# A change to a kernel

A Trainium2 kernel in Tile. Each change is traced through the code before it is run; then its result is given, and at the end why.

## The inputs

From the reference program:

~~~python
kernel_name = 'mk_cond_seq_d1_seqx_r2_8b4419'
_drawn_inputs = setup_inputs
def setup_inputs(seed: int=0):
    np.random.seed(seed)
    _w = jnp.asarray
    def _rec_inputs():
        import jax
        import jax.numpy as jnp
        _rk = jax.random.key(seed)
        x = -0.0003929 + 0.9999 * jax.random.normal(jax.random.fold_in(_rk, 1), (4, 1024, 512), jnp.float32)
        _lenS = 1024 - jax.random.randint(jax.random.fold_in(_rk, 7), (4,), 0, max(1, 1024 // 4) + 1, jnp.int32)
        _lenS2 = 1024 - jax.random.randint(jax.random.fold_in(_rk, 8), (4,), 0, max(1, 1024 // 4) + 1, jnp.int32)
        cond_256 = -0.0209273 + 1.04763 * jax.random.normal(jax.random.fold_in(_rk, 11), (4, 128), jnp.float32)
        return (x, cond_256)
    x, cond_256 = _rec_inputs()
    def _L0_cond_setup():
        import jax, jax.numpy as jnp
        import numpy as np
        EPS = 1e-06
        def act_quant(x):
            scale = 127.0 / jnp.clip(jnp.max(jnp.abs(x), axis=-1, keepdims=True), 1e-05, None)
            return jnp.clip(jnp.round(x * scale), -128.0, 127.0) / scale
        def weight_quant(w):
            scale = 1.0 / jnp.clip(jnp.mean(jnp.abs(w)), 1e-05, None)
            return jnp.clip(jnp.round(w * scale), -1.0, 1.0) / scale
        key = jax.random.key(seed)
        k0, k1, k2, k3, k4 = jax.random.split(key, 5)
        B, S, D, FF, C = (4, 2048, 512, 2048, 128)
        return {'x': jax.random.normal(k0, (B, S, D), jnp.float32), 'cond': jax.random.normal(k1, (B, C), jnp.float32), 'norm_w': jax.random.normal(k2, (D, C), jnp.float32) * 0.02, 'up_w': jax.random.normal(k3, (2 * FF, D), jnp.float32) * 0.02, 'down_w': jax.random.normal(k4, (D, FF), jnp.float32) * 0.02}
    _L0_cond_all = _L0_cond_setup()
    _L0_cond_in = {k: v for k, v in _L0_cond_all.items() if k in ('norm_w', 'up_w', 'down_w')}
    del _L0_cond_all
    return {'x': x, 'cond_256': cond_256, 'L0_cond_norm_w': _L0_cond_in['norm_w'], 'L0_cond_up_w': _L0_cond_in['up_w'], 'L0_cond_down_w': _L0_cond_in['down_w']}
def setup_inputs(seed=0):
    import zlib
    import numpy as np
    out = dict(_drawn_inputs(seed))
    spreads = {}
    factors = {}
    for name, (base, spread) in spreads.items():
        noise = np.random.default_rng([zlib.crc32(name.encode()), seed]).standard_normal(out[name].shape)
        drawn = base * np.exp(spread * noise) if base else spread * noise
        out[name] = jnp.asarray(drawn.astype(out[name].dtype))
    for name, factor in factors.items():
        out[name] = (out[name] * factor).astype(out[name].dtype)
    return out
~~~

## The kernel

This version passes the check below. Parts that the changes do not touch are left out, as marked.

~~~python
from contextlib import ExitStack
import concourse.bass as bass
import concourse.tile as tile
from concourse import bass_isa, mybir
from concourse.masks import make_identity
from concourse._compat import with_exitstack
F32 = mybir.dt.float32
F16 = mybir.dt.float16
BF16 = mybir.dt.bfloat16
I32 = mybir.dt.int32
AF = mybir.ActivationFunctionType
ALU = mybir.AluOpType
AX = mybir.AxisListType
PSUM = bass.MemoryType.PSUM
P = 128
EXPONENT = 0x7F800000
MAGIC = 1.5 * 2.0**23
EPS = 1e-6
W_UP = 2.0**12
X_UP = 2.0**8
C_ALL = 7
SX = {0: 0, 1: 1, 4: 2, 5: 3, 6: 4}
SY = {3: 0, 2: 1}
@with_exitstack
def glu_quant_kernel(
    ctx: ExitStack,
    tc: tile.TileContext,
    x: bass.AP,
    cond: bass.AP,
    norm_w: bass.AP,
    up_w: bass.AP,
    down_w: bass.AP,
    out: bass.AP,
):
    nc = tc.nc
    PE, ACT, DVE, POOL, SP = nc.tensor, nc.scalar, nc.vector, nc.gpsimd, nc.sync
    B, S, D = x.shape
    C = cond.shape[1]
    FF = down_w.shape[1]
    TOK = 512
    HALF = D // 2
    NA = TOK // P
    NK = D // P
    NJ = FF // P
    xf = x.flatten_outer_dims()
    of = out.flatten_outer_dims()
    xv = xf.rearrange("(b h a r) d -> b a r h d", b=B, h=2, a=NA)
    G = P // B
    cpool = ctx.enter_context(tc.tile_pool(name="const", bufs=1))
    sm = ctx.enter_context(tc.tile_pool(name="small", bufs=2))
    wpool = ctx.enter_context(tc.tile_pool(name="work", bufs=2))
    psum = ctx.enter_context(tc.tile_pool(name="psum", bufs=2, space=PSUM))
    ident = cpool.tile([P, P], F32, name="ident")
    make_identity(nc, ident)
    neghalf = cpool.tile([P, 4], F32, name="neghalf")
    DVE.memset(neghalf, -0.5)
    one = cpool.tile([P, 1], F32, name="one")
    DVE.memset(one, 1.0)
    ones = one.to_broadcast([P, P])
    R = cpool.tile([P, 2, NA * 2048], F32, name="R")
    M_AT = NA * C_ALL * HALF
    NSLOT = NJ + 2
    H = cpool.tile([P, NSLOT, 2, TOK], F32, name="H")
    wd = cpool.tile([P, NJ, D], BF16, name="wd")
    SXY = cpool.tile([P, 2, 7, 2, HALF], F16, name="SXY")
    s_dram = tc.dram_tile([NJ, P, 7 * 2 * HALF], F16, name="s_dram")
    rows_dram = tc.dram_tile([P, D], F32, name="rows_dram")
    def t_view(b):
        v = R[:, b % 2].bitcast(F16)[:, : NA * C_ALL * 2 * HALF]
        return v.rearrange("p (a c l k t) -> p a c l k t", a=NA, c=C_ALL, l=2, k=2)
    def q_view(b):
        v = R[:, b % 2].bitcast(BF16)
        return v.rearrange("p (h j t) -> p h j t", h=2, j=NJ)
    def m_view(b, h):
        return R[:, b % 2, M_AT + TOK * h : M_AT + TOK * (h + 1)]
    XP = R[:, 0, 0:4096].bitcast(F16)
    XP = XP.rearrange("p (l k t) -> p l k t", l=2, k=NK)
    S_more = R[:, 0, 4096 : 4096 + 7 * HALF].bitcast(F16).rearrange(
        "p (c w f) -> p c w f", c=7, w=2
    )
    A21 = R[:, 0, 6144 : 6144 + 768].bitcast(F16).rearrange("p (n w f) -> p n w f", n=3, w=2)
    def s_tile(g):
        if g >= NJ:
            return SXY[:, (g + 1) % 2]
        return S_more if g % 3 == 2 else SXY[:, g % 3]
    def h_slots(g, n=1):
        s = g % NSLOT
        return H[:, s : s + n]
    def pow2_floor(t):
        ti = t.bitcast(I32)
        DVE.tensor_scalar(ti, ti, EXPONENT, None, ALU.bitwise_and)
    def bank(tag, bufs, shape=None, name=None):
        return psum.tile(shape or [P, TOK], F32, name=name or tag, tag=tag, bufs=bufs)
    def po_bank(name, shape=None):
        return bank("po", 3, shape, name)
    condT = cpool.tile([P, B], F32, name="condT")
    scT = cpool.tile([P, NK, B], F32, name="scT")
    dx = cpool.tile([P, B], F32, name="dx")
    ux = cpool.tile([P, B], F32, name="ux")
    nw = R[:, 1, 0:512].rearrange("p (k c) -> p k c", k=NK)
    nwT = R[:, 1, 512:1024]
    cg = R[:, 1, 1024:1152].rearrange("p (b o) -> p b o", b=B)
    junk = R[:, 1, 2048:4096].rearrange("p (n d) -> p n d", d=D)
    cn = sm.tile([B, C], F32, name="cn", bufs=1)
    def cond_load():
        SP.dma_start(out=nw, in_=norm_w.rearrange("(k p) c -> p k c", p=P))
        ACT.dma_start(out=cn, in_=cond)
    def cond_prep():
        pc = bank("E", 2, [P, B], "pc")
        PE.transpose(pc, cn, ident[:B, :B])
        DVE.tensor_copy(condT, pc)
        pt = bank("E", 2, [P, D], "pt")
        for k in range(NK):
            PE.transpose(pt[:, k * P : (k + 1) * P], nw[:, k, :], ident)
        DVE.tensor_copy(nwT, pt)
        pq = bank("A", 2, [P, NK, B], "pq")
        for k in range(NK):
            PE.matmul(pq[:, k, :], nwT[:, k * P : (k + 1) * P], condT, start=True, stop=True)
        DVE.tensor_scalar(scT, pq, 1.0, None, ALU.add)
    def cond_range():
        mx = sm.tile([P, B], F32, name="mx", bufs=1)
        DVE.tensor_reduce(
            mx, scT.rearrange("p k b -> p b k"), AX.X, ALU.max, apply_absolute_value=True
        )
        pm = bank("A", 2, [B, P], "pm")
        PE.transpose(pm, mx, ident)
        d4 = sm.tile([B, 1], F32, name="d4", bufs=1)
        DVE.tensor_reduce(d4, pm, AX.X, ALU.max)
        DVE.tensor_scalar(d4, d4, 1e-30, None, ALU.max)
        pow2_floor(d4)
        dg = sm.tile([B, B], F32, name="dg", bufs=1)
        DVE.tensor_scalar(dg, ident[:B, :B], d4, 1.0 / X_UP, ALU.mult, ALU.mult)
        pd = bank("A", 2, [P, B], "pd")
        PE.matmul(pd, ones[:B, :], dg, start=True, stop=True)
        DVE.tensor_copy(dx, pd)
        DVE.reciprocal(ux, dx)
        DVE.tensor_scalar(scT[:, :, 0], scT[:, :, 0], ux[:, 0:1], None, ALU.mult)
    def cond_rows():
        DVE.tensor_copy(cg, condT.rearrange("p (b o) -> p b o", o=1).to_broadcast([P, B, G]))
        pq = po_bank("pq_rows")
        PE.matmul(pq, cg.rearrange("p b o -> p (b o)"), nwT, start=True, stop=True)
        rows = junk[:, 0]
        DVE.tensor_scalar(rows, pq, 1.0, None, ALU.add)
        SP.dma_start(out=rows_dram, in_=rows)
    def cond_load_scale(b):
        sc = wpool.tile([P, D], F32, name=f"sc_{b}", tag="sc", bufs=1)
        for n in range(P // G):
            SP.dma_start(out=sc[n * G : (n + 1) * G, :], in_=rows_dram[b * G : (b + 1) * G, :])
        return sc
    def cond_bring(b, sc):
        DVE.tensor_scalar(sc, sc, ux[:, b : b + 1], None, ALU.mult)
    sw = cpool.tile([P, NJ, 2], F32, name="sw")
    sg0 = sm.tile([P, NJ, 2], F32, name="sg_0", tag="sg")
    up_v = up_w.rearrange("(t j p) d -> j p t d", t=2, p=P)
    W_SLOT = {1: 12, 2: 13, 0: 14}
    iv = {}
    pw = {}
    def wn(j):
        return H[:, W_SLOT[j % 3]]
    def wf(j):
        return H[:, 15 + j % 2].rearrange("p t (n f) -> p (t n) f", n=2)
    sf = H[:, 17].rearrange("p t (n f) -> p (t n) f", n=2)
    def w_load(j):
        for t in (1, 0):
            SP.dma_start(out=wn(j)[:, t], in_=up_v[j][:, t])
    def w_range(j):
        am = sm.tile([P, 2], F32, name=f"wam_{j}", tag="wam")
        DVE.tensor_reduce(am, wn(j), AX.X, ALU.max, apply_absolute_value=True)
        DVE.tensor_scalar(am, am, 1e-30, None, ALU.max)
        pow2_floor(am)
        DVE.tensor_scalar(sw[:, j, :], am, 1.0 / W_UP, None, ALU.mult)
        iv[j] = sm.tile([P, 2], F32, name=f"iv_{j}", tag="iv", bufs=3)
        DVE.reciprocal(iv[j], sw[:, j, :])
        DVE.tensor_scalar(sg0[:, j, :], sw[:, j, :], dx[:, 0:1], None, ALU.mult)
    def w_scale(j):
        for t in (1, 0):
            w = wn(j)[:, t]
            POOL.tensor_scalar(w, w, iv[j][:, t : t + 1], 1.0, ALU.mult, ALU.mult)
    def w_turn(j, banks=None):
        pw[j] = banks or [po_bank(f"pw_{j}_{t}") for t in (1, 0)]
        for n, t in enumerate((1, 0)):
            for k in range(NK):
                PE.transpose(
                    pw[j][n][:, k * P : (k + 1) * P], wn(j)[:, t, k * P : (k + 1) * P], ident
                )
    def a_parts(j):
        s = s_tile(j)
        return s[:, 0:2], A21[:, j % 3], s[:, 5]
    def w_high(j):
        gate, a21, a22 = a_parts(j)
        g, v = (p.rearrange("p (n f) -> p n f", n=2) for p in pw[j])
        ACT.copy(gate[:, :, 0], g)
        ACT.copy(a21[:, 0], v[:, 0])
        ACT.copy(a22[:, 0], v[:, 1])
    def w_low(j):
        gate, a21, a22 = a_parts(j)
        g, v = (p.rearrange("p (n f) -> p n f", n=2) for p in pw[j])
        DVE.tensor_tensor(gate[:, :, 1], g, gate[:, :, 0], ALU.subtract)
        DVE.tensor_tensor(a21[:, 1], v[:, 0], a21[:, 0], ALU.subtract)
        DVE.tensor_tensor(a22[:, 1], v[:, 1], a22[:, 0], ALU.subtract)
    def w_evac(j):
        for n in range(2):
            ACT.copy(wf(j)[:, 2 * n : 2 * n + 2].rearrange("p n f -> p (n f)"), pw[j][n])
    def s_sums(j):
        a11, a12, a21, a22 = (wf(j)[:, n] for n in range(4))
        POOL.tensor_tensor(sf[:, 0], a21, a22, ALU.add)
        POOL.tensor_tensor(sf[:, 2], a11, a21, ALU.subtract)
        POOL.tensor_tensor(sf[:, 1], sf[:, 0], a11, ALU.subtract)
        POOL.tensor_tensor(sf[:, 3], a12, sf[:, 1], ALU.subtract)
    def s_parts(j):
        s = s_tile(j)
        return (s[:, 2:5], sf[:, 0:3]), (s[:, 6:7], sf[:, 3:4])
    def s_high(j):
        for s, f in s_parts(j):
            ACT.copy(s[:, :, 0], f)
    def s_low(j, eng):
        for s, f in s_parts(j):
            eng.tensor_tensor(s[:, :, 1], f, s[:, :, 0], ALU.subtract)
    def s_spill(j):
        SP.dma_start(out=s_dram[j], in_=s_tile(j).rearrange("p c w f -> p (c w f)"))
    CUT = 5 * 2 * HALF
    def s_load_x(g):
        s = s_tile(g)[:, 0:5].rearrange("p c w f -> p (c w f)")
        SP.dma_start(out=s, in_=s_dram[g % NJ, :, :CUT])
    def s_load_y(g):
        s = s_tile(g)[:, 5:7].rearrange("p c w f -> p (c w f)")
        SP.dma_start(out=s, in_=s_dram[g % NJ, :, CUT:])
    wmean = cpool.tile([P, 1], F32, name="wmean")
    wsc = cpool.tile([P, 1], F32, name="wsc")
    wsum = cpool.tile([P, 2 * NK], F32, name="wsum")
    HF = FF // 2
    ND = 2 * NK
    def d_part(n):
        return R[:, 1, n * HF : (n + 1) * HF]
    def d_load(n):
        c, u = n // 2, n % 2
        SP.dma_start(out=d_part(n), in_=down_w[c * P : (c + 1) * P, u * HF : (u + 1) * HF])
    def d_sum(n):
        jk = wpool.tile([P, HF], BF16, name=f"djk_{n}", tag="gm", bufs=1)
        ACT.activation(jk, d_part(n), AF.Abs, accum_out=wsum[:, n : n + 1])
    def d_total():
        part = sm.tile([P, 1], F32, name="wpart", bufs=1)
        DVE.tensor_reduce(part, wsum, AX.X, ALU.add)
        pm = po_bank("pmean", [P, 1])
        PE.matmul(pm, ones, part, start=True, stop=True)
        DVE.tensor_scalar(wmean, pm, 1.0 / (D * FF), 1e-5, ALU.mult, ALU.max)
        DVE.reciprocal(wsc, wmean)
    def d_round(n):
        dn = d_part(n)
        DVE.tensor_scalar(dn, dn, wsc, 1.0, ALU.mult, ALU.min)
        DVE.tensor_scalar(dn, dn, -1.0, MAGIC, ALU.max, ALU.add)
    def d_put(n):
        c, u = n // 2, n % 2
        tn = wpool.tile([P, HF], BF16, name=f"tn_{n}", tag="gm", bufs=1)
        ACT.activation(tn, d_part(n), AF.Copy, bias=-MAGIC)
        SP.dma_start_transpose(wd[:, u * NJ // 2 : (u + 1) * NJ // 2, c * P : (c + 1) * P], tn)
    def rsqrt(ssq, rs):
        DVE.tensor_scalar(ssq, ssq, 1.0 / D, EPS, ALU.mult, ALU.add)
        POOL.tensor_tensor(rs, ssq, neghalf[:, : rs.shape[-1]], ALU.pow)
    class Tokens:
        def __init__(self, b, a, at=None, nx_at=None):
            self.b, self.a = b, a
            if at is None:
                self.xn = wpool.tile([P, 2, D], F32, name=f"xn_{b}_{a}", tag="xn", bufs=1)
                self.xt = wpool.tile([P, 4, HALF], F32, name=f"xt_{b}_{a}", tag="xt", bufs=1)
            else:
                v = h_slots(at, 2)
                self.xn = v[:, 0]
                self.xt = v[:, 1].rearrange("p h (n d) -> p (h n) d", n=2)
            self.nx_at = nx_at
        def load(self):
            SP.dma_start(out=self.xn, in_=xv[self.b, self.a])
        def norm(self):
            b, a = self.b, self.a
            jk = self.xt.rearrange("p (h n) d -> p h (n d)", h=2)
            ssq = sm.tile([P, 2], F32, name=f"ssq_{b}_{a}", tag="ssq")
            self.rs = sm.tile([P, 2], F32, name=f"rs_{b}_{a}", tag="rs")
            for h in range(2):
                ACT.activation(
                    jk[:, h], self.xn[:, h], AF.Square, accum_out=ssq[:, h : h + 1]
                )
            rsqrt(ssq, self.rs)
        def scale(self, sc):
            xn, xt = self.xn, self.xt
            for h in range(2):
                if self.b == 1:
                    r = self.rs[:, h : h + 1]
                    DVE.scalar_tensor_tensor(xn[:, h], xn[:, h], r, sc, ALU.mult, ALU.mult)
                    continue
                ACT.activation(xn[:, h], xn[:, h], AF.Copy, scale=self.rs[:, h : h + 1])
                POOL.tensor_tensor(xn[:, h], xn[:, h], sc, ALU.mult)
            if self.b > 1:
                self.sums()
        def sums(self):
            xn, xt = self.xn, self.xt
            b11, b21 = xn[:, 0, :HALF], xn[:, 0, HALF:]
            b12, b22 = xn[:, 1, :HALF], xn[:, 1, HALF:]
            POOL.tensor_tensor(xt[:, 3], b22, b12, ALU.subtract)
            POOL.tensor_tensor(xt[:, 1], b12, b11, ALU.subtract)
            POOL.tensor_tensor(xt[:, 2], xt[:, 3], b11, ALU.add)
            POOL.tensor_tensor(xt[:, 0], b21, xt[:, 2], ALU.subtract)
        def parts(self):
            nx = self.nx
            return [
                (nx[:, 0:2], self.xn[:, 0].rearrange("p (c d) -> p c d", c=2)),
                (nx[:, 2:3], self.xn[:, 1:2, HALF:]),
                (nx[:, 3:7], self.xt),
            ]
        def high(self):
            if self.nx_at is None:
                self.nx = wpool.tile(
                    [P, C_ALL, 2, HALF], F16, name=f"nx_{self.b}_{self.a}", tag="nx", bufs=1
                )
            else:
                v = h_slots(self.nx_at, 2).bitcast(F16).rearrange("p s h t -> p (s h t)")
                self.nx = v[:, : C_ALL * 2 * HALF].rearrange(
                    "p (c l d) -> p c l d", c=C_ALL, l=2
                )
            for n, f in self.parts():
                ACT.copy(n[:, :, 0], f)
        def low(self, eng):
            for n, f in self.parts():
                eng.tensor_tensor(n[:, :, 1], f, n[:, :, 0], ALU.subtract)
        def turn(self):
            SP.dma_start_transpose(
                t_view(self.b)[:, self.a].rearrange("p c l k t -> p (c l k) t"),
                self.nx.rearrange("p c l d -> p (c l d)"),
            )
    TERMS = [(w, 1 - w, k) for w in (1, 0) for k in range(2)] + [(0, 0, k) for k in range(2)]
    def product(c, g, ps, start, stop):
        s = s_tile(g)[:, SX[c] if c in SX else 5 + SY[c]]
        s = s.rearrange("p w (k f) -> p w k f", k=2)
        tv = t_view(g // NJ)
        o = ps.rearrange("p (a t) -> p a t", t=P)
        for n, (w, l, k) in enumerate(TERMS):
            PE.matmul(
                o, s[:, w, k, :], tv[:, :, c, l, k, :],
                start=start and n == 0, stop=stop and n == len(TERMS) - 1,
                skip_group_check=True,
            )
    def plain(j, t, h, ps):
        gate, a21, a22 = a_parts(j)
        a = [gate[:, 0], gate[:, 1]] if t else [a21, a22]
        a = [v.rearrange("p w (k f) -> p w k f", k=2) for v in a]
        terms = [(w, 1 - w, k) for k in range(NK) for w in (1, 0)]
        high = [(0, 0, k) for k in range(NK)]
        terms = high + terms if j == 0 else terms + high
        for n, (w, l, k) in enumerate(terms):
            PE.matmul(
                ps, a[k // 2][:, w, k % 2, :], XP[:, l, k, h * TOK : (h + 1) * TOK],
                start=n == 0, stop=n == len(terms) - 1,
            )
    sg = {0: sg0}
    def gains(b):
        sg[b] = sm.tile([P, NJ, 2], F32, name=f"sg_{b}", tag="sg")
        DVE.tensor_scalar(sg[b], sw, dx[:, b : b + 1], None, ALU.mult)
    def gain(g, t):
        return sg[g // NJ][:, g % NJ, t : t + 1]
    def h_half(g, h):
        return h_slots(g)[:, 0, h]
    def nothing():
        pass
    def plain_half(j, h, between=nothing):
        pg = bank("A", 2, name=f"pg_{j}_{h}") if h else bank("B", 1, name=f"pg_{j}_{h}")
        plain(j, 1, h, pg)
        t1 = wpool.tile([P, TOK], F32, name=f"g_{j}_{h}", tag="t1")
        ACT.activation(t1, pg, AF.Gelu, scale=gain(j, 1))
        between()
        pv = bank("E", 2, name=f"pv_{j}_{h}")
        plain(j, 0, h, pv)
        DVE.scalar_tensor_tensor(h_half(j, h), pv, gain(j, 0), t1, ALU.mult, ALU.mult)
    live = {}
    def slot(g, x=nothing, y=nothing, z=nothing, middle=nothing, late=nothing):
        up = g < B * NJ
        prev = live.pop(g - 1, None)
        if up:
            cur = live[g] = {}
            cur["A"] = bank("A", 2, name=f"A_{g}")
            product(0, g, cur["A"], True, True)
            pb = bank("B", 1, name=f"B_{g}")
            ACT.copy(pb, cur["A"])
            cur["E"] = bank("E", 2, name=f"E_{g}")
            product(4, g, cur["E"], True, True)
            cur["v"] = wpool.tile([P, TOK], F32, name=f"v_{g}", tag="v")
            ACT.copy(cur["v"], cur["E"])
            product(1, g, pb, False, True)
            cur["t1"] = wpool.tile([P, TOK], F32, name=f"t1_{g}", tag="t1")
            ACT.activation(cur["t1"], pb, AF.Gelu, scale=gain(g, 1))
        if prev:
            product(3, g - 1, prev["A"], False, True)
            DVE.scalar_tensor_tensor(
                h_half(g - 1, 0), prev["A"], gain(g - 1, 0), prev["t1"], ALU.mult, ALU.mult
            )
        x()
        if up:
            product(5, g, cur["A"], False, True)
            cur["t2"] = wpool.tile([P, TOK], F32, name=f"t2_{g}", tag="t2")
# ... lines 398 to 413 left out
    def pair_max(b, i, h):
        v = h_slots(b * NJ + 2 * i, 2)[:, :, h].rearrange("p j t -> p t j")
        m = m_view(b, h)
        if i == 0:
            return [lambda: DVE.tensor_reduce(m, v, AX.X, ALU.max, apply_absolute_value=True)]
        gm = []
        def largest():
            gm.append(wpool.tile([P, TOK], F32, name=f"gm_{b}_{i}_{h}", tag="gm", bufs=1))
            DVE.tensor_reduce(gm[0], v, AX.X, ALU.max, apply_absolute_value=True)
        return [largest, lambda: DVE.tensor_tensor(m, m, gm[0], ALU.max)]
    ready = sm.tile([P, 1], F32, name="ready", bufs=1)
    DVE.memset(ready, 0.0)
    def get_ready():
        POOL.partition_all_reduce(ready, ready, P, bass_isa.ReduceOp.max)
    def am_tile(b):
        return wpool.tile([P, 2 * TOK], F32, name=f"am_{b}", tag="am", bufs=1)
    def token_max(b, h, am):
        c = slice(h * TOK, (h + 1) * TOK)
        POOL.partition_all_reduce(am[:, c], m_view(b, h), P, bass_isa.ReduceOp.max)
    def token_scale(h, am):
        c = slice(h * TOK, (h + 1) * TOK)
        yield 0.5, lambda: DVE.tensor_scalar(
            am[:, c], am[:, c], 1e-5, 1.0 / 127.0, ALU.max, ALU.mult
        )
        def part(n):
            c = slice(n * P, (n + 1) * P)
            return lambda: DVE.reciprocal(am[:, c], am[:, c])
        for n in range(h * NA, (h + 1) * NA):
            yield 0.9, part(n)
    def token_undo(am, dq, h, pd=None):
        n = slice(h * NA, (h + 1) * NA)
        if pd is None:
            pd = po_bank(f"pdq_{h}", [P, NA])
        for a in range(NA):
            c = (h * NA + a) * P
            PE.matmul(
                pd[:, a : a + 1], am[0:1, c : c + P], one[0:1, :], start=True, stop=True
            )
        DVE.reciprocal(dq[:, n], pd)
        DVE.tensor_scalar(dq[:, n], dq[:, n], wmean, None, ALU.mult)
    def grid_of(b, i, h):
        return h_slots(b * NJ + 2 * i, 2)[:, :, h], q_view(b)[:, h, 2 * i : 2 * i + 2]
    def quant_scale(b, i, h, s):
        v, _ = grid_of(b, i, h)
        r = s[:, h * TOK : (h + 1) * TOK].rearrange("p (o t) -> p o t", o=1)
        DVE.tensor_tensor(v, v, r.to_broadcast([P, 2, TOK]), ALU.mult)
    def quant_round(b, i, h):
        v, q = grid_of(b, i, h)
        DVE.tensor_scalar(q, v, MAGIC, MAGIC, ALU.add, ALU.subtract)
    def quant_up(b, i, h):
        v, _ = grid_of(b, i, h)
        ACT.activation(v, v, AF.Copy, bias=MAGIC)
    def quant_down(b, i, h):
        v, q = grid_of(b, i, h)
        ACT.activation(q, v, AF.Copy, bias=-MAGIC)
    def rows_of(b, h, a):
        r = b * S + h * TOK + a * P
        return slice(r, r + P)
    def down_load(b, h, a):
        xr = wpool.tile([P, D], F32, name=f"xr_{b}_{h}_{a}", tag="xr")
        SP.dma_start(out=xr, in_=xf[rows_of(b, h, a), :])
        return xr
    def down_mm(b, h, a, po, js):
        q = q_view(b)
        for j in js:
            PE.matmul(
                po, q[:, h, j, a * P : (a + 1) * P], wd[:, j, :],
                start=j == 0, stop=j == NJ - 1,
            )
    def down_end(b, h, a, po, xr, dq):
        n = h * NA + a
        DVE.scalar_tensor_tensor(xr, po, dq[:, n : n + 1], xr, ALU.mult, ALU.add)
        SP.dma_start(out=of[rows_of(b, h, a), :], in_=xr)
    start_t = sm.tile([P, 1], F32, name="start_t", bufs=1)
    ACT.activation(start_t, neghalf[:, 0:1], AF.Gelu)
    X0 = H[:, 4:8].rearrange("p s h d -> p (s h) d")
    def first_load(h):
        for i in range(2):
            n = 4 * h + 2 * i
            SP.dma_start(
                out=X0[:, n : n + 2],
                in_=xf[n * P : (n + 2) * P, :].rearrange("(s p) d -> p s d", p=P),
            )
    ssq0 = sm.tile([P, 8], F32, name="ssq0", bufs=1)
    rs0 = sm.tile([P, 8], F32, name="rs0", bufs=1)
    def first_sums(n):
        ACT.activation(junk[:, n % 4], X0[:, n], AF.Square, accum_out=ssq0[:, n : n + 1])
        DVE.scalar_tensor_tensor(
            junk[:, (n + 1) % 4], X0[:, n + 1], 1.0, X0[:, n + 1], ALU.mult, ALU.mult,
            accum_out=ssq0[:, n + 1 : n + 2],
        )
    def first_norm(n):
        rsqrt(ssq0[:, n : n + 2], rs0[:, n : n + 2])
    def first_scale(n):
        ACT.activation(X0[:, n], X0[:, n], AF.Copy, scale=rs0[:, n : n + 1])
        POOL.tensor_scalar(
            X0[:, n + 1], X0[:, n + 1], rs0[:, n + 1 : n + 2], 1.0, ALU.mult, ALU.mult
        )
    def first_turn(h, pts):
        for k in range(NK):
            for n in range(NA):
                PE.transpose(
                    pts[k][:, n * P : (n + 1) * P], X0[:, 4 * h + n, k * P : (k + 1) * P], ident
                )
    def first_split(h, k, pt):
        c = slice(h * TOK, (h + 1) * TOK)
        hi = XP[:, 0, k, c]
        ACT.activation(hi, pt, AF.Copy, scale=scT[:, k, 0:1])
        DVE.scalar_tensor_tensor(XP[:, 1, k, c], pt, scT[:, k, 0:1], hi, ALU.mult, ALU.subtract)
    first_load(0)
    cond_load()
    w_load(0)
    first_load(1)
    w_load(1)
    w_load(2)
    cond_prep()
    for n in (0, 2):
        first_sums(n)
        first_norm(n)
    cond_range()
    for n in (0, 2):
        first_scale(n)
    pts = [po_bank(f"ptx_0_{k}") for k in range(3)] + [bank("B", 1, name="ptx_0_3")]
    first_turn(0, pts)
    w_range(0)
    w_scale(0)
    w_turn(0, [bank("E", 2, name=f"pw_0_{t}") for t in (1, 0)])
    for k in range(NK):
        first_split(0, k, pts[k])
        if k == 1:
            w_high(0)
    w_low(0)
    for n in (4, 6):
        first_sums(n)
        first_norm(n)
    for n in (4, 6):
        first_scale(n)
    w_range(1)
    w_scale(1)
    def first_slots():
        pts = [po_bank(f"ptx_1_{k}") for k in range(3)] + [bank("B", 1, name="ptx_1_3")]
        first_turn(1, pts)
        w_evac(0)
        for k in range(NK):
            first_split(1, k, pts[k])
        w_turn(1)
        w_high(1)
        w_low(1)
        w_evac(1)
        w_range(2)
        w_scale(2)
        cond_rows()
    D_LOAD = {0: (4, 5), 1: (6, 7), 2: (0, 1), 3: (2, 3)}
    D_SUM = {1: (4, 5), 2: (6, 7), 3: (0, 1), 4: (2, 3)}
    D_ROUND = {5 + n: n for n in range(ND)}
    PAIRS = {3: [(0, 0), (0, 1)], 4: [(1, 0), (1, 1)], 14: [(6, 0), (6, 1)]}
    for n in range(8):
        PAIRS[6 + n] = [(2 + n // 2, n % 2)]
    TOKENS = {6: 0, 8: 1, 10: 2, 12: 3}
    toks = {}
    def first_batch(j, sc):
        if j == 0:
            w_load(3)
        elif j + 4 < NJ:
            w_load(j + 4)
        for n in D_LOAD.get(j, ()):
            d_load(n)
        if j in TOKENS:
            t = toks[j] = toks[j + 1] = Tokens(1, TOKENS[j])
            t.load()
        if j - 2 in TOKENS:
            toks[j - 2].turn()
        t = toks.get(j)
        odd = t is not None and j not in TOKENS
        if j and j + 1 < NJ:
            s_sums(j + 1)
        if odd:
            t.sums()
        if j and j + 3 < NJ:
            w_range(j + 3)
            w_scale(j + 3)
        plain_half(j, 0)
        if j == 0:
            first_slots()
            w_load(4)
        for i, h in PAIRS.get(j, ()):
            for f in pair_max(0, i, h):
                f()
        if j and j + 1 < NJ:
            s_high(j + 1)
            s_low(j + 1, POOL)
            s_spill(j + 1)
        if j + 2 < NJ:
            w_turn(j + 2)
            w_high(j + 2)
            w_low(j + 2)
            if j:
                w_evac(j + 2)
        plain_half(j, 1)
        if t and not odd:
            t.norm()
        if j == 0:
            w_range(3)
            w_scale(3)
            for n in range(2):
                s_sums(n)
                s_high(n)
                s_low(n, POOL)
                s_spill(n)
            w_evac(2)
        if t and not odd:
            t.scale(sc)
        for n in D_SUM.get(j, ()):
            d_sum(n)
        if j == 4:
            d_total()
        if j - 1 in D_ROUND:
            d_put(D_ROUND[j - 1])
        if odd:
            t.high()
            t.low(DVE)
        if j in D_ROUND:
            d_round(D_ROUND[j])
        if j in (NJ - 3, NJ - 1):
            s_load_x(NJ + (j - NJ + 3) // 2)
            s_load_y(NJ + (j - NJ + 3) // 2)
    first_batch(0, None)
    ctx.enter_context(tc.manual_schedule())
    for j in range(1, NJ):
        if j == 4:
            sc = cond_load_scale(1)
            cond_bring(1, sc)
        first_batch(j, sc if j >= 4 else None)
    PIECES = [
        (0, 0), (0, 1), (1, 0), (1, 1), (2, 0), (3, 0), (4, 0), (5, 0), (6, 0), (2, 1), (7, 0),
        (3, 1), (4, 1), (5, 1), (6, 1), (7, 1),
    ]
    BY_VECTOR = {(0, 0), (0, 1), (1, 0), (4, 0), (6, 0), (7, 0), (7, 1)}
    DOWN = {7: 1, 8: 1, 9: 1, 10: 1, 11: 2, 12: 2}
    SLOT_US = 9.07
    TILE_US = 3.45
    OWN_US = 3.0
    class Filler:
        def __init__(self):
            self.items = []
        def add(self, slot, cost, f, due=None):
            self.items.append((slot, cost, f, due))
        def run(self, now, budget):
            n = 0
            while n < len(self.items):
                slot, cost, f, due = self.items[n]
                assert due is None or now <= due, (now, due)
                if slot > now or (cost > budget and due != now):
                    n += 1
                    if slot <= now:
# ... lines 669 to 672 left out
                f(now)
            return budget
    AFTER = {"x": "y", "y": "z"}
    def after(now, n=1):
        j, p = now
        for _ in range(n):
            j, p = (j, AFTER[p]) if p in AFTER else (j + 1, "x")
        return j, p
    def add_pair(dve, act, b, i, h, at, then=None):
        steps = pair_max(b, i, h)
        for n, f in enumerate(steps):
            def go(now, f=f, last=n == len(steps) - 1):
                f()
                if last and then:
                    then(now)
            dve.add(at, 1.25 if n == 0 else 0.72, go)
    def add_pieces(dve, act, b, s, pieces, at):
        for i, h in pieces:
            slot = min(2 * i + 2, 6 if h == 0 else 8)
            def go(now, i=i, h=h, slot=slot):
                quant_scale(b, i, h, s)
                if (i, h) in BY_VECTOR:
                    quant_round(b, i, h)
                else:
                    act.add(after(now), 1.05, lambda now: quant_up(b, i, h), (slot, "y"))
                    act.add(after(now), 1.05, lambda now: quant_down(b, i, h), (slot, "y"))
            cost = 1.29 + (0.8 if (i, h) in BY_VECTOR else 0)
            dve.add(at, cost, go, (slot, "z" if (i, h) in BY_VECTOR else "x"))
    state = {}
    for b in range(1, B):
        dve, act = Filler(), Filler()
        gains(b)
        am = am_tile(b - 1)
        dq = state[b - 1] = sm.tile([P, 2 * NA], F32, name=f"dq_{b}", tag="dq")
# ... lines 707 to 732 left out
                def make(a=a, at=at, nx_at=nx_at, b=b):
                    toks[a] = Tokens(b + 1, a, at, nx_at)
                    toks[a].load()
# ... lines 736 to 757 left out
            def run(p):
                nonlocal left
                for f, _ in steps.get((j, p), ()):
                    f()
                if p == "x":
                    cap = min(left, 3.9 - mine["x"][0] - (0 if downs else mine["y"][0]))
                    left -= cap - dve.run((j, p), cap)
                elif p == "z":
                    left = dve.run((j, p), left)
                if p != "z":
                    act.run((j, p), act_left[p] - mine[p][1])
            def middle():
                for h, a in downs:
                    pos.append(po_bank(f"po_{b}_{h}_{a}"))
                    down_mm(b - 1, h, a, pos[-1], range(NJ))
            def late():
                for (h, a), xr, po in zip(downs, xrs, pos):
                    down_end(b - 1, h, a, po, xr, dq)
# ... lines 776 to 789 left out
    am = am_tile(b)
    dq = sm.tile([P, 2 * NA], F32, name="dq_end", tag="dq")
    last = NJ // 2 - 1
    old = [(n // NA, n % NA) for n in range(2 * NA)]
    XO = SXY.rearrange("p s c w f -> p (s c w f)").bitcast(F32)
    OLD_AT = {2: 1792, 3: 2304, 4: 2816, 5: 0, 6: 512}
    old_x = {}
    def old_load(n):
        if n in OLD_AT:
            xr = XO[:, OLD_AT[n] : OLD_AT[n] + D]
            SP.dma_start(out=xr, in_=xf[rows_of(b - 1, *old[n]), :])
        else:
            xr = down_load(b - 1, *old[n])
        old_x[n] = xr
    def old_tile(n):
        h, a = old[n]
        name = f"po_{b}_{h}_{a}"
        po = bank({3: "E", 5: "A", 7: "E"}[n], 2, name=name) if n in (3, 5, 7) else po_bank(name)
        down_mm(b - 1, h, a, po, range(NJ))
        return lambda: down_end(b - 1, h, a, po, old_x[n], state[b - 1])
# ... lines 810 to 812 left out
    def half_max(h):
        for f in pair_max(b, last, h):
            f()
        token_max(b, h, am)
    def first_half():
        half_max(0)
        ends.append(old_tile(1))
    slot(B * NJ, x=first_half, z=lambda: half_max(1))
    def half_steps(h):
        for _, f in token_scale(h, am):
            yield f
        for i in range(NJ // 2):
            yield lambda i=i: quant_scale(b, i, h, am)
            if i % 3 == 2:
                yield lambda i=i: quant_round(b, i, h)
            else:
                def rounds(i=i):
                    quant_up(b, i, h)
                    quant_down(b, i, h)
                yield rounds
    XR = R[:, (b - 1) % 2, 0 : 2 * NA * D].rearrange("p (n d) -> p n d", d=D)
    def last_loads():
        for n in range(2 * NA):
            SP.dma_start(out=XR[:, n], in_=xf[rows_of(b, n // NA, n % NA), :])
# ... lines 837 to 873 left out
_INS = ["x", "cond_256", "L0_cond_norm_w", "L0_cond_up_w", "L0_cond_down_w"]
_OUTS = [((4, 1024, 512), "float32")]
def kernel(**inputs):
# ... lines 877 to 883 left out
    for name in _INS:
        a = _np.ascontiguousarray(inputs[name])
        arrays[f"in_{name}_dram"] = a
        args.append(nc.dram_tensor(f"in_{name}_dram", a.shape, _mybir.dt.from_np(a.dtype), kind="ExternalInput").ap())
    for i, (shape, dtype) in enumerate(_OUTS):
        dt = _mybir.dt.from_np(_np.dtype(dtype))
        args.append(nc.dram_tensor(f"out_{i}_dram", shape, dt, kind="ExternalOutput").ap())
# ... lines 891 to 896 left out
~~~

## The check

Each version is built for the chip and then run in the instruction-level simulator with its race detector on. The run must end, and the outputs must be finite and agree with the reference within bounds. A version can fail by a data race, a semaphore race, a deadlock, NaN or inf, wrong values, a read of memory that it has not written, or a refusal by the build. The simulator fills memory that was never written with NaN and refuses most reads of bytes that still belong to an earlier tile. Tile gives a tile its slot at its first write; tiles of one tag take their slots in the order in which the code first writes them, while other ready work may be reordered; a deadlock over slots is found when the kernel is built. The race detector takes semaphore waits and drains, with what follows from them, as order. Queue order serves between TensorE's matmuls and transposes, except in the row-tile case below; on another engine it does not order a compute instruction's write after an earlier compute instruction's read, whatever the distance. It also counts as data races, when nothing orders them, two engines on one PSUM bank and 32-partition quadrant, reads included; two matmuls from different row tiles of one tiling mode into one bank and quadrant; and two Pool instructions in which different Q7 cores both read or both write the same 16 partitions, the cores being counted from each operand's start partition. A wait on an engine's compute instruction covers its earlier compute instructions. Most reads of SBUF or PSUM bytes last written under another tensor's name are refused, padding included.

## Change 1, to the kernel above

~~~diff
--- before.py
+++ after.py
@@ -51,7 +51,6 @@
     wpool = ctx.enter_context(tc.tile_pool(name="work", bufs=2))
     psum = ctx.enter_context(tc.tile_pool(name="psum", bufs=2, space=PSUM))
     ident = cpool.tile([P, P], F32, name="ident")
-    make_identity(nc, ident)
     neghalf = cpool.tile([P, 4], F32, name="neghalf")
     DVE.memset(neghalf, -0.5)
     one = cpool.tile([P, 1], F32, name="one")
@@ -64,6 +63,14 @@
     wd = cpool.tile([P, NJ, D], BF16, name="wd")
     SXY = cpool.tile([P, 2, 7, 2, HALF], F16, name="SXY")
     s_dram = tc.dram_tile([NJ, P, 7 * 2 * HALF], F16, name="s_dram")
+    eye_dram = tc.dram_tile([P * (P + 1)], F32, name="eye_dram")
+    eye = H[:, 8, 0, : P + 1]
+    DVE.memset(eye, 0.0)
+    DVE.memset(eye[:, 0:1], 1.0)
+    warm = H[:, 9, 0].bitcast(F16)[:, :TOK]
+    DVE.memset(warm, 0.0)
+    ACT.dma_start(out=eye_dram.rearrange("(p c) -> p c", p=P), in_=eye)
+    ACT.dma_start(out=ident, in_=eye_dram[: P * P].rearrange("(p c) -> p c", p=P))
     rows_dram = tc.dram_tile([P, D], F32, name="rows_dram")
     def t_view(b):
         v = R[:, b % 2].bitcast(F16)[:, : NA * C_ALL * 2 * HALF]
@@ -104,7 +111,7 @@
     cn = sm.tile([B, C], F32, name="cn", bufs=1)
     def cond_load():
         SP.dma_start(out=nw, in_=norm_w.rearrange("(k p) c -> p k c", p=P))
-        ACT.dma_start(out=cn, in_=cond)
+        SP.dma_start(out=cn, in_=cond)
     def cond_prep():
         pc = bank("E", 2, [P, B], "pc")
         PE.transpose(pc, cn, ident[:B, :B])
@@ -112,18 +119,21 @@
         pt = bank("E", 2, [P, D], "pt")
         for k in range(NK):
             PE.transpose(pt[:, k * P : (k + 1) * P], nw[:, k, :], ident)
-        DVE.tensor_copy(nwT, pt)
+        ACT.copy(nwT, pt)
+    def cond_scale():
         pq = bank("A", 2, [P, NK, B], "pq")
         for k in range(NK):
             PE.matmul(pq[:, k, :], nwT[:, k * P : (k + 1) * P], condT, start=True, stop=True)
         DVE.tensor_scalar(scT, pq, 1.0, None, ALU.add)
-    def cond_range():
+    def cond_largest():
         mx = sm.tile([P, B], F32, name="mx", bufs=1)
         DVE.tensor_reduce(
             mx, scT.rearrange("p k b -> p b k"), AX.X, ALU.max, apply_absolute_value=True
         )
         pm = bank("A", 2, [B, P], "pm")
         PE.transpose(pm, mx, ident)
+        return pm
+    def cond_range(pm):
         d4 = sm.tile([B, 1], F32, name="d4", bufs=1)
         DVE.tensor_reduce(d4, pm, AX.X, ALU.max)
         DVE.tensor_scalar(d4, d4, 1e-30, None, ALU.max)
@@ -163,22 +173,27 @@
     def w_load(j):
         for t in (1, 0):
             SP.dma_start(out=wn(j)[:, t], in_=up_v[j][:, t])
-    def w_range(j):
-        am = sm.tile([P, 2], F32, name=f"wam_{j}", tag="wam")
-        DVE.tensor_reduce(am, wn(j), AX.X, ALU.max, apply_absolute_value=True)
+    def w_range(j, t0=0, t1=2):
+        t = slice(t0, t1)
+        am = sm.tile([P, 2], F32, name=f"wam_{j}_{t0}", tag="wam")[:, t]
+        DVE.tensor_reduce(am, wn(j)[:, t], AX.X, ALU.max, apply_absolute_value=True)
         DVE.tensor_scalar(am, am, 1e-30, None, ALU.max)
         pow2_floor(am)
-        DVE.tensor_scalar(sw[:, j, :], am, 1.0 / W_UP, None, ALU.mult)
-        iv[j] = sm.tile([P, 2], F32, name=f"iv_{j}", tag="iv", bufs=3)
-        DVE.reciprocal(iv[j], sw[:, j, :])
+        DVE.tensor_scalar(sw[:, j, t], am, 1.0 / W_UP, None, ALU.mult)
+        if j not in iv:
+            iv[j] = sm.tile([P, 2], F32, name=f"iv_{j}", tag="iv", bufs=3)
+        DVE.reciprocal(iv[j][:, t], sw[:, j, t])
+    def w_gain(j):
         DVE.tensor_scalar(sg0[:, j, :], sw[:, j, :], dx[:, 0:1], None, ALU.mult)
-    def w_scale(j):
-        for t in (1, 0):
+    def w_scale(j, ts=(1, 0), eng=POOL):
+        for t in ts:
             w = wn(j)[:, t]
-            POOL.tensor_scalar(w, w, iv[j][:, t : t + 1], 1.0, ALU.mult, ALU.mult)
-    def w_turn(j, banks=None):
-        pw[j] = banks or [po_bank(f"pw_{j}_{t}") for t in (1, 0)]
-        for n, t in enumerate((1, 0)):
+            eng.tensor_scalar(w, w, iv[j][:, t : t + 1], 1.0, ALU.mult, ALU.mult)
+    def w_turn(j, banks=None, ts=(1, 0)):
+        if j not in pw:
+            pw[j] = banks or [po_bank(f"pw_{j}_{t}") for t in (1, 0)]
+        for t in ts:
+            n = 1 - t
             for k in range(NK):
                 PE.transpose(
                     pw[j][n][:, k * P : (k + 1) * P], wn(j)[:, t, k * P : (k + 1) * P], ident
@@ -186,18 +201,22 @@
     def a_parts(j):
         s = s_tile(j)
         return s[:, 0:2], A21[:, j % 3], s[:, 5]
-    def w_high(j):
+    def w_high(j, ts=(1, 0)):
         gate, a21, a22 = a_parts(j)
         g, v = (p.rearrange("p (n f) -> p n f", n=2) for p in pw[j])
-        ACT.copy(gate[:, :, 0], g)
-        ACT.copy(a21[:, 0], v[:, 0])
-        ACT.copy(a22[:, 0], v[:, 1])
-    def w_low(j):
+        if 1 in ts:
+            ACT.copy(gate[:, :, 0], g)
+        if 0 in ts:
+            ACT.copy(a21[:, 0], v[:, 0])
+            ACT.copy(a22[:, 0], v[:, 1])
+    def w_low(j, ts=(1, 0)):
         gate, a21, a22 = a_parts(j)
         g, v = (p.rearrange("p (n f) -> p n f", n=2) for p in pw[j])
-        DVE.tensor_tensor(gate[:, :, 1], g, gate[:, :, 0], ALU.subtract)
-        DVE.tensor_tensor(a21[:, 1], v[:, 0], a21[:, 0], ALU.subtract)
-        DVE.tensor_tensor(a22[:, 1], v[:, 1], a22[:, 0], ALU.subtract)
+        if 1 in ts:
+            DVE.tensor_tensor(gate[:, :, 1], g, gate[:, :, 0], ALU.subtract)
+        if 0 in ts:
+            DVE.tensor_tensor(a21[:, 1], v[:, 0], a21[:, 0], ALU.subtract)
+            DVE.tensor_tensor(a22[:, 1], v[:, 1], a22[:, 0], ALU.subtract)
     def w_evac(j):
         for n in range(2):
             ACT.copy(wf(j)[:, 2 * n : 2 * n + 2].rearrange("p n f -> p (n f)"), pw[j][n])
@@ -344,7 +363,7 @@
         a = [v.rearrange("p w (k f) -> p w k f", k=2) for v in a]
         terms = [(w, 1 - w, k) for k in range(NK) for w in (1, 0)]
         high = [(0, 0, k) for k in range(NK)]
-        terms = high + terms if j == 0 else terms + high
+        terms = high + terms if j < 2 else terms + high
         for n, (w, l, k) in enumerate(terms):
             PE.matmul(
                 ps, a[k // 2][:, w, k % 2, :], XP[:, l, k, h * TOK : (h + 1) * TOK],
@@ -484,16 +503,15 @@
         n = h * NA + a
         DVE.scalar_tensor_tensor(xr, po, dq[:, n : n + 1], xr, ALU.mult, ALU.add)
         SP.dma_start(out=of[rows_of(b, h, a), :], in_=xr)
+    ctx.enter_context(tc.manual_schedule())
     start_t = sm.tile([P, 1], F32, name="start_t", bufs=1)
     ACT.activation(start_t, neghalf[:, 0:1], AF.Gelu)
     X0 = H[:, 4:8].rearrange("p s h d -> p (s h) d")
-    def first_load(h):
-        for i in range(2):
-            n = 4 * h + 2 * i
-            SP.dma_start(
-                out=X0[:, n : n + 2],
-                in_=xf[n * P : (n + 2) * P, :].rearrange("(s p) d -> p s d", p=P),
-            )
+    def first_load(n):
+        SP.dma_start(
+            out=X0[:, n : n + 2],
+            in_=xf[n * P : (n + 2) * P, :].rearrange("(s p) d -> p s d", p=P),
+        )
     ssq0 = sm.tile([P, 8], F32, name="ssq0", bufs=1)
     rs0 = sm.tile([P, 8], F32, name="rs0", bufs=1)
     def first_sums(n):
@@ -502,67 +520,104 @@
             junk[:, (n + 1) % 4], X0[:, n + 1], 1.0, X0[:, n + 1], ALU.mult, ALU.mult,
             accum_out=ssq0[:, n + 1 : n + 2],
         )
-    def first_norm(n):
-        rsqrt(ssq0[:, n : n + 2], rs0[:, n : n + 2])
-    def first_scale(n):
-        ACT.activation(X0[:, n], X0[:, n], AF.Copy, scale=rs0[:, n : n + 1])
-        POOL.tensor_scalar(
-            X0[:, n + 1], X0[:, n + 1], rs0[:, n + 1 : n + 2], 1.0, ALU.mult, ALU.mult
+    def rsqrt_newton(t, y):
+        z = sm.tile([P, NA], F32, name="newton", bufs=1)
+        DVE.tensor_scalar(t, t, 1.0 / D, EPS, ALU.mult, ALU.add)
+        DVE.tensor_scalar(
+            y.bitcast(I32), t.bitcast(I32), 0x7FFFFFFF, 1, ALU.bitwise_xor, ALU.logical_shift_right
         )
-    def first_turn(h, pts):
+        DVE.tensor_scalar(y, y, 1.31 * 2.0**62, None, ALU.mult)
+        for _ in range(3):
+            DVE.tensor_tensor(z, y, y, ALU.mult)
+            DVE.scalar_tensor_tensor(z, z, -0.5, t, ALU.mult, ALU.mult)
+            DVE.scalar_tensor_tensor(y, z, 1.5, y, ALU.add, ALU.mult)
+    def first_scale(n, eng):
+        r = rs0[:, n : n + 1]
+        if eng is ACT:
+            ACT.activation(X0[:, n], X0[:, n], AF.Copy, scale=r)
+        else:
+            eng.tensor_scalar(X0[:, n], X0[:, n], r, 1.0, ALU.mult, ALU.mult)
+    def first_turn(n, pts):
         for k in range(NK):
-            for n in range(NA):
-                PE.transpose(
-                    pts[k][:, n * P : (n + 1) * P], X0[:, 4 * h + n, k * P : (k + 1) * P], ident
-                )
-    def first_split(h, k, pt):
+            c = (n % NA) * P
+            PE.transpose(pts[k][:, c : c + P], X0[:, n, k * P : (k + 1) * P], ident)
+    def first_high(h, k, pt):
         c = slice(h * TOK, (h + 1) * TOK)
-        hi = XP[:, 0, k, c]
-        ACT.activation(hi, pt, AF.Copy, scale=scT[:, k, 0:1])
-        DVE.scalar_tensor_tensor(XP[:, 1, k, c], pt, scT[:, k, 0:1], hi, ALU.mult, ALU.subtract)
+        ACT.activation(XP[:, 0, k, c], pt, AF.Copy, scale=scT[:, k, 0:1])
+    def first_low(h, k, pt):
+        c = slice(h * TOK, (h + 1) * TOK)
+        DVE.scalar_tensor_tensor(
+            XP[:, 1, k, c], pt, scT[:, k, 0:1], XP[:, 0, k, c], ALU.mult, ALU.subtract
+        )
+    def keep_warm(n):
+        pz = bank("A", 2, name="pz")
+        for i in range(n):
+            PE.matmul(pz, warm[:, :P], warm, start=True, stop=True)
     first_load(0)
     cond_load()
+    first_load(2)
     w_load(0)
-    first_load(1)
+    first_load(4)
     w_load(1)
+    first_load(6)
     w_load(2)
-    cond_prep()
+    keep_warm(10)
     for n in (0, 2):
         first_sums(n)
-        first_norm(n)
-    cond_range()
-    for n in (0, 2):
-        first_scale(n)
-    pts = [po_bank(f"ptx_0_{k}") for k in range(3)] + [bank("B", 1, name="ptx_0_3")]
-    first_turn(0, pts)
-    w_range(0)
-    w_scale(0)
-    w_turn(0, [bank("E", 2, name=f"pw_0_{t}") for t in (1, 0)])
-    for k in range(NK):
-        first_split(0, k, pts[k])
-        if k == 1:
-            w_high(0)
-    w_low(0)
+    cond_prep()
+    keep_warm(2)
+    rsqrt_newton(ssq0[:, 0:4], rs0[:, 0:4])
+    cond_scale()
+    keep_warm(2)
+    pm = cond_largest()
+    ptx = [po_bank(f"ptx_0_{k}") for k in range(3)] + [bank("B", 1, name="ptx_0_3")]
+    w_range(0, 1, 2)
+    for n in range(NA):
+        first_scale(n, ACT)
+    cond_range(pm)
+    for n in range(NA):
+        first_turn(n, ptx)
+    w_scale(0, (1,), DVE)
+    w_turn(0, [bank("E", 2, name=f"pw_0_{t}") for t in (1, 0)], (1,))
+    first_high(0, 0, ptx[0])
+    w_high(0, (1,))
+    w_low(0, (1,))
+    first_low(0, 0, ptx[0])
+    w_range(0, 0, 1)
+    w_scale(0, (0,))
+    w_gain(0)
+    for k in range(1, NK):
+        first_high(0, k, ptx[k])
+        first_low(0, k, ptx[k])
+    w_turn(0, ts=(0,))
+    w_high(0, (0,))
+    w_low(0, (0,))
+    w_range(1)
+    w_gain(1)
+    w_scale(1)
     for n in (4, 6):
         first_sums(n)
-        first_norm(n)
-    for n in (4, 6):
-        first_scale(n)
-    w_range(1)
-    w_scale(1)
-    def first_slots():
-        pts = [po_bank(f"ptx_1_{k}") for k in range(3)] + [bank("B", 1, name="ptx_1_3")]
-        first_turn(1, pts)
-        w_evac(0)
-        for k in range(NK):
-            first_split(1, k, pts[k])
-        w_turn(1)
-        w_high(1)
-        w_low(1)
-        w_evac(1)
-        w_range(2)
-        w_scale(2)
-        cond_rows()
+    plain_half(0, 0)
+    rsqrt(ssq0[:, 4:8], rs0[:, 4:8])
+    for n in range(4, 8):
+        first_scale(n, ACT if n % 2 else POOL)
+    w_turn(1)
+    w_high(1)
+    w_low(1)
+    w_load(3)
+    plain_half(1, 0)
+    ptx = [po_bank(f"ptx_1_{k}") for k in range(3)] + [bank("B", 1, name="ptx_1_3")]
+    for n in range(NA, 2 * NA):
+        first_turn(n, ptx)
+    for k in range(NK):
+        first_high(1, k, ptx[k])
+        first_low(1, k, ptx[k])
+    w_load(4)
+    w_range(2)
+    w_gain(2)
+    w_scale(2)
+    w_evac(0)
+    plain_half(0, 1)
     D_LOAD = {0: (4, 5), 1: (6, 7), 2: (0, 1), 3: (2, 3)}
     D_SUM = {1: (4, 5), 2: (6, 7), 3: (0, 1), 4: (2, 3)}
     D_ROUND = {5 + n: n for n in range(ND)}
@@ -572,9 +627,7 @@
     TOKENS = {6: 0, 8: 1, 10: 2, 12: 3}
     toks = {}
     def first_batch(j, sc):
-        if j == 0:
-            w_load(3)
-        elif j + 4 < NJ:
+        if j + 4 < NJ:
             w_load(j + 4)
         for n in D_LOAD.get(j, ()):
             d_load(n)
@@ -585,21 +638,19 @@
             toks[j - 2].turn()
         t = toks.get(j)
         odd = t is not None and j not in TOKENS
-        if j and j + 1 < NJ:
+        if j + 1 < NJ:
             s_sums(j + 1)
         if odd:
             t.sums()
-        if j and j + 3 < NJ:
+        if j + 3 < NJ:
             w_range(j + 3)
+            w_gain(j + 3)
             w_scale(j + 3)
         plain_half(j, 0)
-        if j == 0:
-            first_slots()
-            w_load(4)
         for i, h in PAIRS.get(j, ()):
             for f in pair_max(0, i, h):
                 f()
-        if j and j + 1 < NJ:
+        if j + 1 < NJ:
             s_high(j + 1)
             s_low(j + 1, POOL)
             s_spill(j + 1)
@@ -607,26 +658,16 @@
             w_turn(j + 2)
             w_high(j + 2)
             w_low(j + 2)
-            if j:
-                w_evac(j + 2)
+            w_evac(j + 2)
         plain_half(j, 1)
+        if j == 5:
+            d_total()
         if t and not odd:
             t.norm()
-        if j == 0:
-            w_range(3)
-            w_scale(3)
-            for n in range(2):
-                s_sums(n)
-                s_high(n)
-                s_low(n, POOL)
-                s_spill(n)
-            w_evac(2)
         if t and not odd:
             t.scale(sc)
         for n in D_SUM.get(j, ()):
             d_sum(n)
-        if j == 4:
-            d_total()
         if j - 1 in D_ROUND:
             d_put(D_ROUND[j - 1])
         if odd:
@@ -637,9 +678,34 @@
         if j in (NJ - 3, NJ - 1):
             s_load_x(NJ + (j - NJ + 3) // 2)
             s_load_y(NJ + (j - NJ + 3) // 2)
-    first_batch(0, None)
-    ctx.enter_context(tc.manual_schedule())
-    for j in range(1, NJ):
+    for n in D_LOAD[0] + D_LOAD[1]:
+        d_load(n)
+    s_sums(0)
+    s_high(0)
+    s_low(0, POOL)
+    s_spill(0)
+    cond_rows()
+    w_turn(2)
+    w_high(2)
+    w_low(2)
+    w_evac(1)
+    plain_half(1, 1)
+    w_load(5)
+    w_range(3)
+    w_gain(3)
+    w_scale(3)
+    s_sums(1)
+    s_high(1)
+    s_low(1, POOL)
+    s_spill(1)
+    w_evac(2)
+    w_turn(3)
+    w_high(3)
+    w_low(3)
+    w_evac(3)
+    for n in D_SUM[1]:
+        d_sum(n)
+    for j in range(2, NJ):
         if j == 4:
             sc = cond_load_scale(1)
             cond_bring(1, sc)
~~~

### Trace

1. The diff, hunk by hunk.
- `make_identity` goes. `eye` (H slot 8), `warm` (slot 9) and `eye_dram` arrive, and `ident` is filled by a DMA.
- `cn` moves to the SP queue.
- `cond_prep` and `cond_range` are split, and `nwT` is copied by ACT.
- `w_range`, `w_scale`, `w_turn`, `w_high` and `w_low` take a subset of t, and `w_gain` is separate.
- `plain` uses the high-first order for j < 2.
- `tc.manual_schedule()` moves ahead of the whole opening.
- `rsqrt_newton`, `first_high`, `first_low` and `keep_warm` (tag A) are new.
- The opening is rewritten (tags A, B, E, po).
- `first_batch` loses its j == 0 branches, and `d_total` moves to j == 5.
- A hand-written stretch replaces `first_batch(0)` and `first_batch(1)`, and the loop starts at 2.

2. Is the identity right? Each row of `eye` has 129 elements with 1.0 in column 0, so the ones lie at flat offsets 129p. Read back in rows of 128, offset 129p is row p, column p. The last one, 127*129 = 16383, is inside the 16384 elements read. The second DMA reads what the first wrote through `eye_dram`, a tracked tile, so Tile puts a wait between them; the Trainium skill's DMA page says that one queue alone would not order them. Closed.

3. Are the `warm` operands legal and written? `DVE.memset(warm, 0.0)` writes 512 fp16 elements, 256 words of H slot 9. lhsT is [128,128], rhs is [128,512], and the output is one 2 KiB bank. X0 holds slots 4 to 7, wn 12 to 14, wf 15 and 16, sf 17, so slots 8 and 9 are free until `plain_half(8, ...)`. Closed.

4. Does `rsqrt_newton` converge? For t = 1 the bits are 0x3F800000. The xor gives 0x407FFFFF and the shift 0x203FFFFF, about 1.5*2^-63. Times 1.31*2^62 that is about 0.98. The step `y = (1.5 - 0.5*t*y*y)*y` squares a small error three times. `z` is [P,4], as are `ssq0[:, 0:4]` and `rs0[:, 0:4]`. Closed.

5. Tag A in the opening: pz, pz, pq, pz, pm, pd. pq takes the first pz's bank, and that pz has no reader. pm takes pq's after `DVE.tensor_scalar(scT, pq, ...)`, which is earlier in the code. pd takes the third pz's. Closed.

6. Tag E has two banks. First writes in code order are pc, pt, pw_0_1 (`w_turn(0, ..., (1,))`), pw_0_0 (`w_turn(0, ts=(0,))`), then pv_0_0 in `plain_half(0, 0)`. pw_0_1 takes pc's bank after the copy to condT, and pw_0_0 takes pt's after `ACT.copy(nwT, pt)`. pv_0_0 is the fifth tile and needs the bank of pw_0_1.
 Who reads pw_0_1 last? `w_high(0, (1,))` and `w_low(0, (1,))` come earlier, but `w_evac(0)` also reads it: `ACT.copy(wf(j)[...], pw[j][n])` for n = 0 and 1. That call now stands just before `plain_half(0, 1)`, after `plain_half(0, 0)`, `w_turn(1)`, `w_high(1)`, `plain_half(1, 0)` and the second half's turns.

7. Can PE get past pv_0_0? With the stretch under `manual_schedule`, taken as keeping each engine's code order, PE has: pg_0_0, pv_0_0 (waits for the release of pw_0_1), `w_turn(1)`, and so on. ACT has: Gelu of pg_0_0, its share of `first_scale`, `w_high(1)`, ..., `w_evac(0)`. `w_high(1)` reads banks that PE's `w_turn(1)` fills, and `w_turn(1)` is behind pv_0_0. So pv_0_0 waits for `w_evac(0)`, which is behind `w_high(1)`, which waits for `w_turn(1)`, which is behind pv_0_0. That is a cycle.
 The version before had pv_0_0 ahead of `w_evac(0)` too, inside `first_batch(0, None)`, but that ran before `ctx.enter_context(tc.manual_schedule())`, where ready work such as `w_evac(0)` could be moved ahead. The moved line removes that freedom.

8. Tag po, three banks: ptx_0_0, ptx_0_1, ptx_0_2, pw_1_1, pw_1_0, ptx_1_0, ptx_1_1, ptx_1_2, pq_rows, pw_2_1, pw_2_0. ptx_1_0 gets the bank of ptx_0_2. ptx_1_1 needs the bank of pw_1_1, which `w_evac(1)` reads last. `w_evac(1)` stands after `cond_rows()` and `w_turn(2)`, while `first_turn(4, ptx)` already writes `pts[1]`. In code order ACT's `first_high(1, 1, ...)` waits for ptx_1_1 and stands ahead of `w_evac(1)`. This is a second cycle of the same kind, independent of the first.

9. If the scheduler could still hoist both evacuations, is the rest whole? w_range calls: 0 (two halves), 1, 2, 3 by hand. `first_batch(2)` calls `w_range(j + 3)`, which is 5. Nothing calls `w_range(4)`, `w_gain(4)` or `w_scale(4)`; formerly `first_batch(1)` did. So `sw[:, 4]` and `sg0[:, 4]` are never written, and `plain_half(4, 0)` reads `gain(4, 1)` as its Gelu scale.
 Likewise the s_sums calls are 0 and 1 by hand, then 3 from `first_batch(2)`. Block 2 is never spilled, so `s_load_x` with g % NJ == 2 would read unwritten `s_dram[2]`. That path ends in NaN or a refused read, in the simulator.

10. Remaining places. `d_total` at j == 5 follows `d_sum` of parts 2 and 3 at j == 4 and precedes `d_round` at 5; closed. `d_load` of parts 4 to 7 writes R[:, 1, 4096:8192], clear of junk (2048:4096) and nwT (512:1024); closed. iv has three buffers, and iv[3] follows `w_scale(0)`; closed. wn(3) reuses slot 14 after `w_turn(0)`; closed.

11. Weighing. The missing block 4 gains and block 2 sums rule out a right result on every schedule, but they show only when the program runs. The slot cycles of steps 7 and 8 are met earlier, at the build, provided that the manual schedule keeps code order, as its placement suggests. What is uncertain is that reading; were work still reordered, unwritten memory would come first. The forecast is a deadlock over the PSUM slots.

Verdict before the run: it deadlocks (chance of passing: 3 in 100).

### Result

The version deadlocked.

~~~text
DeadlockException: Deadlock detected!
Tile pv_0_0_273 (needed by I-274, InstMatmult from kernel.py::368) is waiting for a slot of tag 'E' of pool 'psum' (bufs=2); all of that tag's slots are held by pw_0_0_213, pw_0_1_212.
If the tiles on a line above must be live at the same time, raise bufs= for their tag or give some of them another tag.
  line 957, in kernel: with _tile.TileContext(nc) as tc:
~~~

## Trying a fix

Steps 6 and 7 found it: `pv_0_0_273` lacks a tag 'E' slot because `pw_0_0_213` and `pw_0_1_212` await the late `w_evac(0)`. The `w_evac(1)` placement of step 8 and the block 4 and block 2 omissions of step 9 are mended too.

~~~diff
--- before.py
+++ after.py
@@ -593,4 +593,5 @@
     w_high(0, (0,))
     w_low(0, (0,))
+    w_evac(0)
     w_range(1)
     w_gain(1)
@@ -605,4 +606,5 @@
     w_high(1)
     w_low(1)
+    w_evac(1)
     w_load(3)
     plain_half(1, 0)
@@ -617,5 +619,4 @@
     w_gain(2)
     w_scale(2)
-    w_evac(0)
     plain_half(0, 1)
     D_LOAD = {0: (4, 5), 1: (6, 7), 2: (0, 1), 3: (2, 3)}
@@ -689,5 +690,4 @@
     w_high(2)
     w_low(2)
-    w_evac(1)
     plain_half(1, 1)
     w_load(5)
@@ -704,4 +704,11 @@
     w_low(3)
     w_evac(3)
+    w_range(4)
+    w_gain(4)
+    w_scale(4)
+    s_sums(2)
+    s_high(2)
+    s_low(2, POOL)
+    s_spill(2)
     for n in D_SUM[1]:
         d_sum(n)
~~~

Every opening tile of tags A, B, E and po then has its readers in code ahead of the first write that needs its bank. Slots 15 and 16 of `H` are free for both early evacuations, and `s_sums(2)` reads slot 15 before `w_evac(4)` refills it. The added calls need no new tile space beyond `wam` and `iv`. The chief remaining risk is the 0x7FFFFFFF immediate in `rsqrt_newton`, or a fault in code not yet simulated; a pass is likelier. Chance of passing: 83 in 100.

The patched version passed the check.

The run confirms that the five hunks together build and compute right; it tests none of them alone, so it does not prove the step 8 and 9 hunks singly, and the patched version was not run on a chip. The patch cures the fault. It gives up the late place of both evacuations on ACT; `w_evac(0)` could also be passed as `between` to `plain_half(0, 0)`, behind its Gelu.

## Why change 1 failed

A tile that needs a reused slot waits for the last reader of the slot's old tile, so under a schedule that keeps each engine's code order that reader has to stand, on its own engine, ahead of everything that waits for the new tile, directly or through work queued behind the new tile's first write. The rule follows from bank reuse and in-order queues. Before the change `w_evac(0)` came on ACT directly after the Gelu of `pg_0_0`, which does not wait for `pv_0_0`, and the manual schedule had not begun.

On a chip. The build stops while the instructions are being ordered, so no program exists and nothing reaches a chip.

The trace in hindsight. The verdict was right, and step 7 decided it. The end of step 7 is wrong in what it implies: the version before did not need `w_evac(0)` to be moved ahead, since on ACT nothing in front of that call waited for `pv_0_0`. The call's new place behind `w_high(1)` closes the cycle, not the lost freedom alone.

Step 7 rested on a reading of `manual_schedule` as keeping each engine's code order; the refused slot of tag E supports it. The build stopped at that tile, so the po cycle of step 8 and the missing work of step 9 were not run. From the code both hold, and the patched version, which mends them together with the first fault, passed. Which later reads would have met `s_dram[2]` lies partly in left-out lines.

To carry over. When a manual schedule is extended over code that was ordered freely before, or a tile's last reader is moved inside one, list each tag's tiles in first-write order and check that the last reader of the tile whose slot is reused stands, on its own engine, ahead of anything that depends on the new tile or on work queued behind its first write.
